# A change to a kernel

A Trainium2 kernel in raw Bass. Each change is traced through the code before it is run; then its result is given, and at the end why.

## The inputs

From the reference program:

~~~python
kernel_name = 'mk_xattn_seq_d1_seqx_r8_61e8bb'
~~~

The reference program's inputs, by name, type and shape:

~~~text
x: float32 [8, 256, 256]
ctx_2048: float32 [8, 1601, 256]
mask_BxS2_bf1: bool [8, 1601]
L0_xattn_ln1_w: float32 [256]
L0_xattn_ln1_b: float32 [256]
L0_xattn_q_w: float32 [256, 256]
L0_xattn_q_b: float32 [256]
L0_xattn_k_w: float32 [256, 256]
L0_xattn_k_b: float32 [256]
L0_xattn_v_w: float32 [256, 256]
L0_xattn_v_b: float32 [256]
L0_xattn_cproj_w: float32 [256, 256]
L0_xattn_cproj_b: float32 [256]
L0_xattn_ln2_w: float32 [256]
L0_xattn_ln2_b: float32 [256]
L0_xattn_fc_w: float32 [256, 1024]
L0_xattn_fc_b: float32 [1024]
L0_xattn_proj_w: float32 [1024, 256]
L0_xattn_proj_b: float32 [256]
~~~

## The kernel

This version passes the check below. Parts that the changes do not touch are left out, as marked.

~~~python
from contextlib import ExitStack
import numpy as np
import concourse.bass as bass
from concourse import mybir
F32 = mybir.dt.float32
F32R = mybir.dt.float32r
BF16 = mybir.dt.bfloat16
U8 = mybir.dt.uint8
I32 = mybir.dt.int32
ALU = mybir.AluOpType
ACT = mybir.ActivationFunctionType
AX = mybir.AxisListType
P = 128
B, LQ, LK, D = 8, 256, 1601, 256
H, HD = 16, 16
INNER = 4 * D
KC = D // P
TOK = B * LQ // P
QT = LQ // P
KT = -(-LK // P)
KP = KT * P
TAIL = LK - (KT - 1) * P
HG = 4
SLOTS = H // HG
HM = P // HD
VW = HD + 1
NT = [3, 3, 3, 4]
CH = len(NT)
T0 = [sum(NT[:c]) for c in range(CH)]
# ... lines 30 to 35 stand in the diff
MASKROW, MAXROW = 3 * HD, 3 * HD + 1
KROWS = MAXROW + 1
SCALE = 1.0 / float(np.sqrt(HD))
# ... lines 39 to 41 left out
TG = 512
NTG = B * LQ // TG
# ... lines 44 to 99 stand in the diff
def build(nc, x, ctx_t, mask, w_kv, w_qc, fc, pj, cols, rows, ident, out):
    stack = ExitStack()
    with stack:
        def sb(name, shape, dt, where=stack):
            return where.enter_context(nc.sbuf_tensor(name, shape, dt))
# ... lines 105 to 111 stand in the diff
        S = stack.enter_context(nc.psum_tensor("S", [P, 4, 512], F32))
        O = stack.enter_context(nc.psum_tensor("O", [P, 2, 512], F32))
        MB = stack.enter_context(nc.psum_tensor("MB", [P, 512], F32))
        XB = stack.enter_context(nc.psum_tensor("XB", [P, 512], F32))
        KB = O[:, 1, :]
# ... lines 117 to 126 left out
        rs1 = sb("rs1", [P, 4, TOK], F32)
# ... lines 128 to 131 left out
        mx = sb("mx", [P, 2, QT, BLK], F32R)
        mxp = sb("mxp", [P, QT, HG, 4], F32)
        mrow = sb("mrow", [P, 2, QT * BLK], F32)
        ot = sb("ot", [P, QBLK, BLK], F32)
# ... lines 136 to 142 stand in the diff
        bv_s, bc_s, pjb_s = (rows_s[:, i, :] for i in range(3))
        mid = ExitStack()
        kst = sb("kst", [P, SLOTS, NJ, KP], F32R, mid)
        qst = sb("qst", [P, SLOTS, NJ, LQ], F32R, mid)
        kst_d, qst_d = kst[:].bitcast(F32), qst[:].bitcast(F32)
        mid.close()
        last = ExitStack()
        g = sb("g", [P, 2, TG], F32, last)
        g_hi = sb("g_hi", [P, NI, TG], F32R, last)
        g_lo = sb("g_lo", [P, NI, TG], F32R, last)
# ... lines 153 to 159 stand in the diff
        mk_f = pr[0:B, 2:4, :].rearrange("p a n -> p (a n)")[:, 0:LK]
# ... lines 161 to 174 stand in the diff
        fc_hi = sb("fc_hi", [P, KC, INNER], F32R, late)
        fc_lo = sb("fc_lo", [P, KC, INNER], F32R, late)
# ... lines 177 to 187 left out
        v_out, q_out = sem("v_out"), sem("q_out")
        mask_out, some_out, some_in, ones_in, mlpw_in, xagain_in = map(
            sem, ("mask_out", "some_out", "some_in", "ones_in", "mlpw_in", "xagain_in"))
        pads_set, w_split, mask_steps = map(sem, ("pads_set", "w_split", "mask_steps"))
        hi_done, lo_done, kh_done, qh_done, ql_done = map(sem, ("hi_done", "lo_done", "kh_done", "qh_done", "ql_done"))
        ln_steps, ln_root = sem("ln_steps"), sem("ln_root")
# ... lines 194 to 197 left out
        kb_ready, kb_taken, mb_ready, mb_taken, xb_ready, xb_taken = map(
            sem, ("kb_ready", "kb_taken", "mb_ready", "mb_taken", "xb_ready", "xb_taken"))
# ... lines 200 to 229 left out
        first = section("first")
        whole = section("whole")
# ... lines 232 to 237 left out
        XA_VAR = 4 * QT + 1
        XB0 = XA_VAR + 5
        XB_VAR = XB0 + 2 * (TOK - 2 * QT) + 1
        def failed(eng):
            eng.wait_ge(flag_done, 1)
# ... lines 243 to 249 stand in the diff
            for g_ in halves:
                r0, h0 = g_ * HALF, HG * (s % 2) + NJ * g_
                eng.dma_start(kst_d[r0:r0 + 2 * HD, s, :, 0:LK], rows_of[:, h0:h0 + NJ, 0:LK]).then_inc(s_.slot_in[s], 16)
                eng.dma_start(kst_d[r0 + 2 * HD:r0 + 3 * HD, s, :, 0:LK], rows_of[0:HD, h0:h0 + NJ, 0:LK]
                              ).then_inc(s_.slot_in[s], 16)
# ... lines 255 to 268 left out
        def first_fill(eng, b, s, halves=range(2)):
            eng.wait_ge(q_out, 32 * (b + 1))
            k_landed(eng, UK * b + CH * (s // 2 + 1))
            if b == 0:
                eng.wait_ge(mask_out, 16)
                eng.wait_ge(ones_in, 16 * 6)
            else:
                eng.wait_ge(first.scores_done, STEPS * (b - 1) + KT * (s + 1))
            fill(eng, first, b, s, halves)
        @block.sync
        def _(sp):
            def store_k(b, mt, c):
                u, t, n = UK * b + CH * mt + c, T0[c] * P, NK[c]
                sp.wait_ge(kb_taken, k_use(b, mt, c) + 1)
                sp.dma_start(k_scr[b, mt, :, :, t:t + n].rearrange("r p t -> p r t"),
                             kpart[:, u % KBUF, :, 0:n].bitcast(F32)).then_inc(k_out[u % KBUF], 16)
# ... lines 285 to 294 left out
            def first_rows(b, s):
                sp.wait_ge(mrow_done, rows_use(b, s) + 1)
                send_rows(first, b, s)
            def constant_rows():
                for r0 in (0, HALF):
                    sp.dma_start(kst_d[r0 + MASKROW:r0 + MASKROW + 1, :, :, LK:KP].rearrange("p s j t -> p (s j) t"),
# ... lines 301 to 308 stand in the diff
            load_ctx(sp, 0, 1)
            load_ctx(sp, 0, 2)
            sp.dma_start(w_qc_s[:], w_qc).then_inc(wqc_in, 16)
            load_ctx(sp, 0, 3)
            sp.dma_start(hid[:, 2 * QT:TOK, :], x[2 * QT:TOK].rearrange("n p d -> p n d")).then_inc(xrest_in, 16)
# ... lines 314 to 326 left out
            first_rows(0, 0)
            first_rows(0, 1)
# ... lines 329 to 349 stand in the diff
                for t in range(TOK):
                    sp.wait_ge(s_.ob_done, t + 1)
                    sp.dma_start(out[t * P:(t + 1) * P, :], ob[:, t % 2, :]).then_inc(s_.out_done[t % 2], 16)
                for i in range(2):
                    sp.wait_ge(s_.out_done[i], 16 * TOK // 2)
            store_out(first)
            sp.wait_ge(v_out, 16 * B)
            with failed(sp):
                for s in range(SLOTS):
                    sp.sem_inc(whole.mrow_in[s], ONE)
                sp.wait_ge(pads_set, 11)
                constant_rows()
                sp.wait_ge(ones_in, 16 * 12)
                sp.dma_start(hid[:], x.rearrange("n p d -> p n d")).then_inc(xagain_in, 16)
                with sp.Fori(0, B) as b:
# ... lines 365 to 372 stand in the diff
                store_out(whole)
        @block.gpsimd
        def _(pool):
            nc.gpsimd.memset(ones[:], 1.0).then_inc(pads_set, 1)
# ... lines 377 to 399 stand in the diff
                rows_ = slice(QT * b, QT * b + QT)
                nc.gpsimd.tensor_tensor(hid[:, rows_, :], hid[:, rows_, :], bc_s.unsqueeze(1).broadcast_to([P, QT, D]),
                                        ALU.add).then_inc(xb_done, 1)
# ... lines 403 to 406 left out
            pool.wait_ge(rows_in, 16)
            x_bias(0)
# ... lines 409 to 415 stand in the diff
            pool.wait_ge(mlpw_in, 32)
# ... lines 417 to 437 left out
        def _(act):
            act.dma_start(mk_u, mask).then_inc(mask_in, 16)
            act.dma_start(cols_s[:], cols).then_inc(cols_in, 16)
            act.dma_start(rows_s[:], rows.partition_broadcast(P)).then_inc(rows_in, 16)
# ... lines 442 to 457 stand in the diff
                    act.wait_ge(s_.yt_ready, KC * c + k + 1)
# ... lines 459 to 462 left out
            def gelus(s_):
                for c in range(NTG):
# ... lines 465 to 473 left out
                    if c == 0 and s_ is first:
                        h_root(first, 1, HEAD, TOK)
            def next_ctx(b, c):
# ... lines 477 to 488 stand in the diff
            act.wait_ge(pads_set, 4)
            act.wait_ge(mask_in, 16)
            nc.scalar.activation(mk_f, mk_u, ACT.Copy).then_inc(mask_steps, 1)
# ... lines 492 to 498 left out
            first_fill(act, 0, 0, [1])
            first_fill(act, 0, 1)
# ... lines 501 to 527 stand in the diff
        @block.vector
        def _(dve):
# ... lines 530 to 558 left out
            def x_stats(n):
                nc.vector.bn_stats(st[:, n, :], hid[:, n, :]).then_inc(ln_steps, 1)
# ... lines 561 to 566 left out
            def x_normalise(b):
                for q in range(QT):
                    n = QT * b + q
                    last = nc.vector.tensor_scalar(xn[:, q, :], hid[:, n, :], mv1[:, n, 0:1], rs1[:, 2, n:n + 1],
                                                   ALU.subtract, ALU.mult)
                last.then_inc(xn_done, 1)
            def k_evac(b, mt, c):
# ... lines 574 to 577 left out
                dve.wait_ge(kb_ready, use + 1)
                nc.vector.tensor_scalar(kpart[:, i, 0, 0:n], KB[:, 0:n], bk_s[:, mt:mt + 1], None, ALU.add
                                        ).then_inc(kh_done, 1)
                dve.wait_ge(kh_done, u + 1)
# ... lines 582 to 598 stand in the diff
                    last = nc.vector.tensor_scalar(xT[:, k, :], XB[:, k * LQ:(k + 1) * LQ], ln1_w[:, k:k + 1],
                                                   ln1_b[:, k:k + 1], ALU.mult, ALU.add)
                last.then_inc(xb_taken, 1)
            def q_evac(b, use):
                dve.wait_ge(some_in, 16)
                dve.wait_ge(xb_ready, use + 1)
# ... lines 605 to 615 left out
            def max_evac(b, s, j, kb, mb):
# ... lines 617 to 628 stand in the diff
                    dve.wait_ge(mb_taken, mb + 1)
                    dve.wait_ge(kb_taken, kb + 1)
# ... lines 631 to 638 left out
            def take_o(b, s):
                n = SLOTS * b + s
                if n > 0:
                    dve.wait_ge(good_steps, n + 1)
                    dve.wait_ge(first.att_filled, n)
                dve.wait_ge(first.o_ready, n + 1)
                turn_o().then_inc(first.o_taken, 1)
# ... lines 646 to 656 left out
            def divide(b, s):
                n = SLOTS * b + s
                dve.wait_ge(first.o_taken, n + 1)
                if n >= 2:
                    dve.wait_ge(first.att_done, n // 2)
                quotient(first, n, s)
                if s % 2 == 1:
                    dve.wait_ge(first.att_filled, n + 1)
                    turn_att(s).then_inc(first.att_done, 1)
# ... lines 666 to 670 left out
            def hidden(b, use):
                rows_ = slice(QT * b, QT * b + QT)
                dve.wait_ge(xb_done, b + 1)
                dve.wait_ge(xb_ready, use + 1)
                nc.vector.tensor_tensor(hid[:, rows_, :], XB[:, :].rearrange("p (q d) -> p q d", q=QT), hid[:, rows_, :],
                                        ALU.add).then_inc(xb_taken, 1)
                dve.wait_ge(xb_taken, use + 1)
                h_stats(first, b)
# ... lines 679 to 683 left out
            def rs_rows(r, t0, t1):
                return [r[:, i, t0:t1] for i in range(4)]
# ... lines 686 to 714 left out
            def mlp(s_):
                for c in range(NTG):
# ... lines 717 to 733 left out
                    for t in range(TT):
# ... lines 735 to 738 left out
                        nc.vector.tensor_tensor(ob[:, n % 2, :], O[:, n % 2, 0:D], pjb_s, ALU.add).then_inc(s_.ob_half, 1)
# ... lines 740 to 747 stand in the diff
            nc.vector.memset(mx[:].bitcast(F32), 0.0).then_inc(mx_zeroed, 1)
            nc.vector.memset(att[:], 0.0).then_inc(att_zeroed, 1)
            dve.wait_ge(x_in, 16)
            for n in range(2 * QT):
                x_stats(n)
            x_moments(0, 2 * QT, 2 * QT)
# ... lines 754 to 832 stand in the diff
                    for i, (q, k, w) in enumerate(ALLKEYS):
# ... lines 834 to 869 left out
        def _(pe):
            def product3(dst, w, m):
                terms = [(a, c) for (wh, wl), (mh, ml) in zip(w, m) for a, c in ((wh, mh), (wh, ml), (wl, mh))]
                for i, (a, c) in enumerate(terms):
                    last = nc.tensor.matmul(dst, a, c, start=i == 0, stop=i == len(terms) - 1)
                return last
            def bank_free(taken, uses):
                if uses > 0:
                    pe.wait_ge(taken, uses)
            def k_unit(b, mt, c):
                n, cut = NKE[c], slice(mt * P, (mt + 1) * P)
                if mt == 0:
# ... lines 882 to 895 stand in the diff
                for k in range(KC):
                    for q in range(QT):
                        last = nc.tensor.transpose(XB[:, k * LQ + q * P:k * LQ + (q + 1) * P],
                                                   xn[:, q, k * P:(k + 1) * P], idn[:])
                last.then_inc(xb_ready, 1)
            def q_unit(use):
                bank_free(xb_taken, use)
                for mt in range(2):
                    for k in range(KC):
                        last = nc.tensor.matmul(XB[:, mt * LQ:(mt + 1) * LQ], w_qc_s[:, 0, k, mt * P:(mt + 1) * P],
                                                xT[:, k, :], start=k == 0, stop=k == KC - 1)
                last.then_inc(xb_ready, 1)
# ... lines 908 to 921 left out
            def score_products(s, kt, n):
                for j in range(NJ):
                    for g_ in range(2):
                        rows_ = slice(g_ * HALF, g_ * HALF + KROWS)
                        last = nc.tensor.matmul(S[:, 2 * (n % 2) + g_, j * LQ:(j + 1) * LQ],
# ... lines 927 to 936 stand in the diff
                s, kt = divmod(n, KT)
                if kt == 0:
                    pe.wait_ge(first.mrow_in[s], ROWS_IN * (b + 1))
                if STEPS * b + n >= 2:
                    pe.wait_ge(first.exp_done, STEPS * b + n - 1)
                score_products(s, kt, n).then_inc(first.scores_done, 1)
# ... lines 943 to 953 stand in the diff
                for q in range(QT):
                    for k in range(KC):
                        last = nc.tensor.matmul(XB[:, q * D:(q + 1) * D], attT[:, k, q * P:(q + 1) * P],
                                                w_qc_s[:, 1, k, :], start=k == 0, stop=k == KC - 1)
                return last
            def cproj(b, use):
                pe.wait_ge(first.att_done, SLOTS // 2 * (b + 1))
                bank_free(xb_taken, use)
                cproj_products().then_inc(xb_ready, 1)
# ... lines 963 to 979 left out
            def mlp(s_):
                for c in range(NTG):
# ... lines 982 to 997 left out
                    for t in range(TT):
# ... lines 999 to 1004 left out
                        for i in range(NI):
# ... lines 1006 to 1008 left out
                            for m, (w, v) in enumerate(((g_hi, pj_hi), (g_hi, pj_lo), (g_lo, pj_hi))):
                                last = nc.tensor.matmul(O[:, n % 2, 0:D], w[:, i, cut], v[:, i, :],
                                                        start=i == 0 and m == 0, stop=i == NI - 1 and m == 2)
                        last.then_inc(s_.pj_ready, 1)
            pe.sem_inc(whole.exp_done, ONE)
# ... lines 1014 to 1075 stand in the diff
                pe.wait_ge(whole.slot_in[s], 16 * (FILLS + 1) * (b + 1))
                for h in range(HG):
# ... lines 1078 to 1083 left out
            with failed(pe):
                pe.wait_ge(again_zeroed, 1)
                with pe.Fori(0, B) as b:
                    for s in range(SLOTS):
                        all_maxima(SLOTS * b + s, b, s)
                        pe.wait_ge(whole.mrow_in[s], ONE + ROWS_IN * (b + 1))
                        for kt in range(KT):
                            n = KT * s + kt
                            pe.wait_ge(whole.exp_done, STEPS * b + n + ONE)
                            score_products(s, kt, n).then_inc(whole.scores_done, 1)
# ... lines 1094 to 1100 stand in the diff
                    cproj_products().then_inc(x_ready, 1)
# ... lines 1102 to 1138 left out
~~~

## The check

Each version is built for the chip and then run in the instruction-level simulator with its race detector on. The run must end, and the outputs must be finite and agree with the reference within bounds. A version can fail by a data race, a semaphore race, a deadlock, NaN or inf, wrong values, a read of memory that it has not written, or a refusal by the build. The simulator fills memory that was never written with NaN and refuses most reads of bytes that still belong to an earlier tile. The race detector takes semaphore waits and drains, with what follows from them, as order. Queue order serves between TensorE's matmuls and transposes, except in the row-tile case below; on another engine it does not order a compute instruction's write after an earlier compute instruction's read, whatever the distance. It also counts as data races, when nothing orders them, two engines on one PSUM bank and 32-partition quadrant, reads included; two matmuls from different row tiles of one tiling mode into one bank and quadrant; and two Pool instructions in which different Q7 cores both read or both write the same 16 partitions, the cores being counted from each operand's start partition. A wait on an engine's compute instruction covers its earlier compute instructions. Most reads of SBUF or PSUM bytes last written under another tensor's name are refused, padding included.

## Change 1, to the kernel above

~~~diff
--- before.py
+++ after.py
@@ -30,6 +30,7 @@
 NK = [min(LK, (T0[c] + NT[c]) * P) - T0[c] * P for c in range(CH)]
 NKE = [n + n % 2 for n in NK]
 NKM = max(NKE)
+CTX = LK + LK % 2
 CHUNK = [c for c in range(CH) for _ in range(NT[c])]
 HALF = P // 2
 NJ = HG // 2
@@ -44,56 +45,51 @@
 TT = TG // P
 NI = INNER // P
 QG = HG * LQ
-PBUF = 4
+PBUF = 6
 STEPS = SLOTS * KT
-PAIRS = STEPS // 2
+QUADS = STEPS // 4
 SAMPLE = 256
 KBUF = 4
 CTX_AT = [24, 28, 32, 36]
-K_AT = {0: (0, 0), 2: (0, 1), 4: (0, 2), 6: (0, 3), 8: (1, 0), 10: (1, 1), 12: (1, 2), 14: (1, 3)}
-V_AT = {0: 0, 1: 1, 6: 2, 7: 3, 9: 4, 11: 5, 12: 6, 13: 7, 15: 8, 16: 9, 18: 10, 20: 11, 22: 12}
-MAX_AT = {3: (0, 2, 0), 5: (0, 2, 1), 9: (0, 3, 0), 11: (0, 3, 1),
-          15: (1, 0, 0), 17: (1, 0, 1), 21: (1, 1, 0), 23: (1, 1, 1)}
-DIV_AT = {1: SLOTS - 1, 8: 0, 14: 1, 21: 2}
-CPROJ_AT, XT_AT, Q_AT = 3, 4, 5
-XSUMS_AT = {6 + i: 2 * QT + i for i in range(TOK - 2 * QT)}
-YN_AT, YT_AT = 13, 16
-STRADDLE = (7, 20)
+K_AT = {0: (0, 0), 1: (0, 1), 3: (0, 2), 4: (0, 3), 5: (1, 0), 7: (1, 1), 8: (1, 2), 10: (1, 3)}
+V_AT = {0: 0, 5: 1, 6: 2, 9: 3, 10: 4, 11: 5, 12: 6}
+MAX_AT = {1: (0, 2, 0), 2: (0, 2, 1), 5: (0, 3, 0), 6: (0, 3, 1),
+          8: (1, 0, 0), 9: (1, 0, 1), 11: (1, 1, 0), 12: (1, 1, 1)}
+CPROJ_AT, XT_AT, Q_AT = 1, 2, 3
+STRADDLE = {0: 2, 3: 3, 10: 1}
+XSUMS_AT = {3 + i: (2 * QT + 2 * i, 2 * QT + 2 * i + 1) for i in range(TOK // 2 - QT)}
+YN_AT, YT_AT = 8, 9
 BLK = 32
 QBLK = LQ // BLK
-HEAD_K = [(mt, c) for mt in range(2) for c in range(CH)]
-HEAD_MAX = [(s, j) for s in range(2) for j in range(NJ)]
+KV = -(-KT // 2)
+HEAD_K = ["k00", "k01", "k02", "k03", "k10", "k11", "k12", "k13", "m00", "m01", "m10", "m11"]
+HEAD_MAX = ["m00", "m01", "m10", "m11"]
+HEAD_X = ["v0", "xt", "q", "v1", "v2", "v3", "v4", "v5", "v6"]
 class Section:
     pass
-def kb_pairs(b):
-    return sorted([p for p in K_AT if b + 1 < B] + [p for p, (d, _, _) in MAX_AT.items() if b + d < B])
-def mb_pairs(b):
-    return sorted(p for p, (d, _, _) in MAX_AT.items() if b + d < B)
-def xb_pairs(b):
-    return sorted(([CPROJ_AT] if b > 0 else []) + ([XT_AT, Q_AT] + list(V_AT) if b + 1 < B else []))
-def uses_before(head, pairs, b, p):
-    return head + sum(len(pairs(i)) for i in range(b)) + sum(q < p for q in pairs(b))
-KB_HEAD = len(HEAD_K) + len(HEAD_MAX)
-MB_HEAD = len(HEAD_MAX)
-XB_HEAD = KT + 2
-def kb_use(b, p):
-    return uses_before(KB_HEAD, kb_pairs, b, p)
-def mb_use(b, p):
-    return uses_before(MB_HEAD, mb_pairs, b, p)
-def xb_use(b, p):
-    return uses_before(XB_HEAD, xb_pairs, b, p)
-def pair_of(table, what):
-    return [p for p, w in table.items() if w == what][0]
-XB_END = XB_HEAD + sum(len(xb_pairs(b)) for b in range(B))
-MB_END = MB_HEAD + sum(len(mb_pairs(b)) for b in range(B))
-KB_END = KB_HEAD + sum(len(kb_pairs(b)) for b in range(B))
-HEAD_X = ["v0", "v1", "v2", "xt", "q"] + [f"v{t}" for t in range(3, KT)]
+def max_quads(b):
+    return [j for j, (d, _, _) in MAX_AT.items() if b + d < B]
+def k_quads(b):
+    return list(K_AT) if b + 1 < B else []
+def x_quads(b):
+    return ([CPROJ_AT] if b > 0 else []) + ([XT_AT, Q_AT] + list(V_AT) if b + 1 < B else [])
+def uses_before(head, quads, b, j):
+    return head + sum(len(quads(i)) for i in range(b)) + sum(q < j for q in quads(b))
+def mb_use(b, j):
+    return uses_before(len(HEAD_MAX), max_quads, b, j)
+def xb_use(b, j):
+    return uses_before(len(HEAD_X), x_quads, b, j)
+def kb_use_max(b, j):
+    return uses_before(len(HEAD_K), max_quads, b, j) + uses_before(0, k_quads, b, j)
+def kb_use_k(b, j):
+    return uses_before(len(HEAD_K), max_quads, b, j + 1) + uses_before(0, k_quads, b, j)
+def quad_of(table, what):
+    return [j for j, w in table.items() if w == what][0]
+XB_END, MB_END, KB_END = xb_use(B, 0), mb_use(B, 0), kb_use_max(B, 0)
 def k_use(b, mt, c):
-    return HEAD_K.index((mt, c)) if b == 0 else kb_use(b - 1, pair_of(K_AT, (mt, c)))
-def v_use(b, kt):
-    return HEAD_X.index(f"v{kt}") if b == 0 else xb_use(b - 1, pair_of(V_AT, kt))
-def q_use(b):
-    return HEAD_X.index("q") if b == 0 else xb_use(b - 1, Q_AT)
+    return HEAD_K.index(f"k{mt}{c}") if b == 0 else kb_use_k(b - 1, quad_of(K_AT, (mt, c)))
+def v_use(b, i):
+    return HEAD_X.index(f"v{i}") if b == 0 else xb_use(b - 1, quad_of(V_AT, i))
 def rows_use(b, s):
     return SLOTS * b + s
 ALLKEYS = [(q, k, KP // 4) for q in range(QT) for k in range(0, KP, KP // 4)]
@@ -105,7 +101,7 @@
         def sem(name):
             return stack.enter_context(nc.semaphore(name))
         k_scr = nc.dram_tensor("k_scr", [B, 2, 2, P, KP], F32).ap()
-        v_scr = nc.dram_tensor("v_scr", [B, P, SLOTS, KT * HG * VW], F32).ap()
+        v_scr = nc.dram_tensor("v_scr", [B, P, KT, H * VW], F32).ap()
         q_scr = nc.dram_tensor("q_scr", [B, 2, 2, P, LQ], F32).ap()
         mask_scr = nc.dram_tensor("mask_scr", [B, LK], F32).ap()
         some_scr = nc.dram_tensor("some_scr", [1, B], F32).ap()
@@ -136,7 +132,7 @@
         rec = sb("rec", [P, QBLK], F32)
         att = sb("att", [P, QBLK, BLK], F32)
         attT = sb("attT", [P, KC, LQ], F32)
-        ones = sb("ones", [2, LQ], F32)
+        ones = sb("ones", [2, P], F32)
         some_b = sb("some_b", [B, 2], F32)
         ln1_w, ln1_b, ln2_w, ln2_b = (cols_s[:, 2 * i:2 * i + 2] for i in range(4))
         bq_s, bk_s, fcb_s = cols_s[:, 8:10], cols_s[:, 10:12], cols_s[:, 12:20]
@@ -153,7 +149,7 @@
         ob = sb("ob", [P, 2, D], F32, last)
         last.close()
         kst_room = sb("kst_room", [P, SLOTS * NJ * (KP + LQ)], F32)
-        vsl = sb("vsl", [P, 2, SLOTS, KT, HG * VW], F32)
+        vsl = sb("vsl", [P, 2, KT, H * VW], F32)
         pr = sb("pr", [P, PBUF, QG], F32)
         w_raw = pr[:, 0, :].rearrange("p (a k d) -> p a k d", a=2, k=KC)
         mk_u = pr[0:B, 1, :].bitcast(U8)[:, 0:LK]
@@ -161,14 +157,16 @@
         early = ExitStack()
         w_hi = sb("w_hi", [P, 2, KC, D], F32R, early)
         w_lo = sb("w_lo", [P, 2, KC, D], F32R, early)
-        c_hi = sb("c_hi", [P, CH, KC, NKM], F32R, early)
-        cT = sb("cT", [P, CH, KC, NKM], F32, early)
-        c_lo = sb("c_lo", [P, CH, KC, NKM], F32R, early)
+        c_hi = sb("c_hi", [P, KC, CTX], F32R, early)
+        cT = sb("cT", [P, KC, CTX], F32, early)
+        c_lo = sb("c_lo", [P, KC, CTX], F32R, early)
         kpart = sb("kpart", [P, KBUF, 2, NKM], F32R, early)
         qpart = sb("qpart", [P, 2, 2, LQ], F32R, early)
         xn = sb("xn", [P, QT, D], F32, early)
         early.close()
         qf, xT = xn, attT
+        def keys(t, c, n):
+            return t[:, :, T0[c] * P:T0[c] * P + n]
         late = ExitStack()
         fc_raw = sb("fc_raw", [P, KC, INNER], F32, late)
         pj_raw = sb("pj_raw", [P, NI, D], F32, late)
@@ -243,7 +241,7 @@
             return eng.If(eng.value_load(flag[0:1, 0:1], min_val=0, max_val=1) < 1)
         block = stack.enter_context(nc.Block())
         def load_ctx(eng, b, c):
-            eng.dma_start(cT[:, c, :, 0:NK[c]], ctx_t[b, :, :, T0[c] * P:T0[c] * P + NK[c]].rearrange("k p t -> p k t")
+            eng.dma_start(keys(cT, c, NK[c]), ctx_t[b, :, :, T0[c] * P:T0[c] * P + NK[c]].rearrange("k p t -> p k t")
                           ).then_inc(ctx_in[c], 16)
         def fill(eng, s_, b, s, halves=range(2)):
             rows_of = k_scr[bass.ds(b, 1), s // 2].rearrange("o r (d h) t -> (o r d) h t", h=HM)
@@ -301,8 +299,8 @@
                                  ones[0:1, 0:KP - LK].unsqueeze(1).broadcast_to([1, SLOTS * NJ, KP - LK])).then_inc(ones_in, 16)
                     sp.dma_start(kst_d[r0 + MAXROW:r0 + MAXROW + 1, :, :, :].rearrange("p s j (n t) -> p (s j n) t", t=P),
                                  ones[1:2, 0:P].unsqueeze(1).broadcast_to([1, SLOTS * NJ * KT, P])).then_inc(ones_in, 16)
-                    sp.dma_start(qst_d[r0 + MASKROW:r0 + MASKROW + 1, :, :, :].rearrange("p s j t -> p (s j) t"),
-                                 ones[1:2, 0:LQ].unsqueeze(1).broadcast_to([1, SLOTS * NJ, LQ])).then_inc(ones_in, 16)
+                    sp.dma_start(qst_d[r0 + MASKROW:r0 + MASKROW + 1, :, :, :].rearrange("p s j (n t) -> p (s j n) t", t=P),
+                                 ones[1:2, 0:P].unsqueeze(1).broadcast_to([1, SLOTS * NJ * QT, P])).then_inc(ones_in, 16)
             sp.dma_start(w_raw, w_kv).then_inc(wkv_in, 16)
             load_ctx(sp, 0, 0)
             sp.dma_start(hid[:, 0:2 * QT, :], x[0:2 * QT].rearrange("n p d -> p n d")).then_inc(x_in, 16)
@@ -329,21 +327,22 @@
             for b in range(B):
                 first_fill(sp, b, 3)
                 if b + 1 < B:
-                    for c in range(3):
-                        store_k(b + 1, 0, c)
+                    store_k(b + 1, 0, 0)
+                    store_k(b + 1, 0, 1)
                 first_rows(b, 2)
                 if b + 1 < B:
+                    store_k(b + 1, 0, 2)
                     store_q(b + 1)
                     store_k(b + 1, 0, 3)
                     first_fill(sp, b + 1, 0)
                     store_k(b + 1, 1, 0)
-                    store_k(b + 1, 1, 1)
                 first_rows(b, 3)
                 if b + 1 < B:
+                    store_k(b + 1, 1, 1)
+                    first_fill(sp, b + 1, 1)
                     store_k(b + 1, 1, 2)
-                    first_fill(sp, b + 1, 1)
+                    first_rows(b + 1, 0)
                     store_k(b + 1, 1, 3)
-                    first_rows(b + 1, 0)
                     first_fill(sp, b + 1, 2)
                     first_rows(b + 1, 1)
             def store_out(s_):
@@ -365,8 +364,9 @@
                     sp.wait_ge(whole.h_steps, ONE + b)
                     for s in range(SLOTS):
                         fill(sp, whole, b, s)
-                        sp.dma_start(vsl[:, 0, s, :, :].rearrange("p t w -> p (t w)"),
-                                     v_scr[bass.ds(b, 1), :, s, :].rearrange("o p w -> (o p) w")).then_inc(whole.slot_in[s], 16)
+                        sp.dma_start(vsl[:, 0, :, s * HG * VW:(s + 1) * HG * VW],
+                                     v_scr[bass.ds(b, 1), :, :, s * HG * VW:(s + 1) * HG * VW].rearrange("o p t w -> (o p) t w")
+                                     ).then_inc(whole.slot_in[s], 16)
                     for s in range(SLOTS):
                         sp.wait_ge(max_taken, ONE + USES * (SLOTS * b + s + 1))
                         send_rows(whole, b, s)
@@ -377,23 +377,23 @@
             pool.wait_ge(pads_set, 1)
             nc.gpsimd.memset(ones[0:1, :], -MASKED).then_inc(pads_set, 1)
             nc.gpsimd.memset(kst_d[:, :, :, LK:KP], 0.0).then_inc(pads_set, 1)
-            nc.gpsimd.memset(cT[:, CH - 1, :, NK[-1]:NKM], 0.0).then_inc(pads_set, 1)
+            nc.gpsimd.memset(cT[:, :, LK:CTX], 0.0).then_inc(pads_set, 1)
             def v_pads(par, before):
                 pool.wait_ge(pads_set, before)
-                nc.gpsimd.memset(vsl[:, par].rearrange("p s t (h w) -> p (s t h) w", w=VW)[:, :, HD], 1.0).then_inc(pads_set, 1)
+                nc.gpsimd.memset(vsl[:, par].rearrange("p t (h w) -> p (t h) w", w=VW)[:, :, HD], 1.0).then_inc(pads_set, 1)
                 pool.wait_ge(pads_set, before + 1)
-                nc.gpsimd.memset(vsl[64:P, par, :, KT - 1, :], 0.0).then_inc(pads_set, 1)
+                nc.gpsimd.memset(vsl[64:P, par, KT - 1, :], 0.0).then_inc(pads_set, 1)
                 pool.wait_ge(pads_set, before + 2)
-                nc.gpsimd.memset(vsl[64:TAIL, par, :, KT - 1, :], 1.0).then_inc(pads_set, 1)
+                nc.gpsimd.memset(vsl[64:TAIL, par, KT - 1, :], 1.0).then_inc(pads_set, 1)
                 pool.wait_ge(pads_set, before + 3)
             def c_high(b, c):
                 pool.wait_ge(ctx_in[c], 16 * (b + 1))
                 n = NKE[c]
-                nc.gpsimd.tensor_copy(c_hi[:, c, :, 0:n], cT[:, c, :, 0:n]).then_inc(hi_done, 1)
+                nc.gpsimd.tensor_copy(keys(c_hi, c, n), keys(cT, c, n)).then_inc(hi_done, 1)
             def c_low(b, c):
                 pool.wait_ge(hi_done, CH * b + c + 1)
                 n = NKE[c]
-                nc.gpsimd.tensor_tensor(c_lo[:, c, :, 0:n], cT[:, c, :, 0:n], c_hi[:, c, :, 0:n].bitcast(F32),
+                nc.gpsimd.tensor_tensor(keys(c_lo, c, n), keys(cT, c, n), keys(c_hi, c, n).bitcast(F32),
                                         ALU.subtract).then_inc(lo_done, 1)
             def x_bias(b):
                 pool.wait_ge(xn_done, b + 1)
@@ -409,7 +409,7 @@
             for b in range(1, B):
                 for c in range(CH):
                     pool.wait_ge(kb_ready, k_use(b - 1, 1, c) + 1)
-                    pool.wait_ge(xb_ready, v_use(b - 1, T0[c] + NT[c] - 1) + 1)
+                    pool.wait_ge(xb_ready, v_use(b - 1, (T0[c] + NT[c] - 1) // 2) + 1)
                     c_high(b, c)
                     c_low(b, c)
                 x_bias(b)
@@ -442,16 +442,16 @@
             act.dma_start(idn[:], ident).then_inc(idn_in, 16)
             def high(c):
                 act.wait_ge(ctx_in[c], 16)
-                nc.scalar.activation(c_hi[:, c, :, 0:NKE[c]], cT[:, c, :, 0:NKE[c]], ACT.Copy).then_inc(hi_done, 1)
+                nc.scalar.activation(keys(c_hi, c, NKE[c]), keys(cT, c, NKE[c]), ACT.Copy).then_inc(hi_done, 1)
             def x_root(t0, t1, steps):
                 act.wait_ge(ln_steps, steps)
                 nc.scalar.activation(rs1[:, 1, t0:t1], rs1[:, 0, t0:t1], ACT.Sqrt).then_inc(ln_root, 1)
             def h_root(s_, i, t0, t1):
                 act.wait_ge(s_.var_done, i + 1)
                 nc.scalar.activation(rs[:, 1, t0:t1], rs[:, 0, t0:t1], ACT.Sqrt).then_inc(s_.root_done, 1)
-            def exponential(s_, b, n):
+            def exponential(s_, b, n, buf):
                 act.wait_ge(s_.scores_done, STEPS * b + n + 1)
-                nc.scalar.activation(pr[:, n % PBUF, :], S[:, 2 * (n % 2):2 * (n % 2) + 2, :]
+                nc.scalar.activation(pr[:, buf, :], S[:, 2 * (n % 2):2 * (n % 2) + 2, :]
                                      .rearrange("p a n -> p (a n)"), ACT.Exp).then_inc(s_.exp_done, 1)
             def y_t(s_, c):
                 for k in range(KC):
@@ -477,12 +477,12 @@
                 act.wait_ge(lo_done, CH * (b - 1) + c + 1)
                 load_ctx(act, b, c)
             def store_v(b):
-                act.wait_ge(xb_taken, v_use(b, KT - 1) + 1)
-                act.dma_start(v_scr[b], vsl[:, b % 2].rearrange("p s t w -> p s (t w)")).then_inc(v_out, 16)
+                act.wait_ge(xb_taken, v_use(b, KV - 1) + 1)
+                act.dma_start(v_scr[b], vsl[:, b % 2]).then_inc(v_out, 16)
             def load_mlp():
                 k_landed(act, UK * B)
                 act.wait_ge(q_out, 32 * B)
-                act.wait_ge(xb_taken, v_use(B - 1, KT - 1) + 1)
+                act.wait_ge(xb_taken, v_use(B - 1, KV - 1) + 1)
                 act.dma_start(fc_raw[:], fc).then_inc(mlpw_in, 16)
                 act.dma_start(pj_raw[:], pj).then_inc(mlpw_in, 16)
             act.wait_ge(cols_in, 16)
@@ -501,27 +501,25 @@
             first_fill(act, 0, 2)
             for b in range(B):
                 for n in range(STEPS):
-                    if n == 10 and b == 0:
-                        store_v(0)
+                    if n == 10:
+                        store_v(b)
                     if n in CTX_AT and b + 2 < B:
                         next_ctx(b + 2, CTX_AT.index(n))
-                    if n == 48 and b + 1 < B:
-                        store_v(b + 1)
-                    if n == 44 and b + 2 == B:
+                    if n == 4 and b + 1 == B:
                         load_mlp()
-                    if b == 0 and n == 40:
+                    if b == 0 and n == 46:
                         x_root(2 * QT, TOK, XB_VAR)
                     if b == B - 1 and n == 20:
                         h_root(first, 0, 0, HEAD)
-                    if b == B - 1 and n == 2 * YT_AT + 4:
+                    if b == B - 1 and n == 4 * YT_AT + 6:
                         act.wait_ge(mlpw_lo, 2)
                         y_t(first, 0)
-                    exponential(first, b, n)
+                    exponential(first, b, n, (STEPS * b + n) % PBUF)
             gelus(first)
             with failed(act):
                 with act.Fori(0, B) as b:
                     for n in range(STEPS):
-                        exponential(whole, b, n)
+                        exponential(whole, b, n, n % PBUF)
                 h_root(whole, 0, 0, TOK)
                 y_t(whole, 0)
                 gelus(whole)
@@ -582,17 +580,19 @@
                 nc.vector.scalar_tensor_tensor(out=kpart[:, i, 1, 0:n], in0=KB[:, 0:n], scalar=bk_s[:, mt:mt + 1],
                                                in1=kpart[:, i, 0, 0:n].bitcast(F32), op0=ALU.add, op1=ALU.subtract
                                                ).then_inc(kb_taken, 1)
-            def v_evac(b, kt):
-                m = TAIL if kt == KT - 1 else P
-                if kt == 0:
+            def v_evac(b, i):
+                tiles = slice(2 * i, min(2 * i + 2, KT))
+                m, n = (P, 2) if i < KV - 1 else (TAIL, 1)
+                if i == 0:
                     dve.wait_ge(pads_set, 7 if b == 0 else 10)
                     if b >= 2:
                         dve.wait_ge(v_out, 16 * (b - 1))
-                dve.wait_ge(xb_ready, v_use(b, kt) + 1)
+                dve.wait_ge(xb_ready, v_use(b, i) + 1)
                 nc.vector.tensor_tensor(
-                    vsl[0:m, b % 2, :, kt, :].rearrange("p s (h w) -> p s h w", w=VW)[:, :, :, 0:HD],
-                    XB[0:m, 0:D].rearrange("p (s h d) -> p s h d", s=SLOTS, d=HD),
-                    bv_s[0:m, :].rearrange("p (s h d) -> p s h d", s=SLOTS, d=HD), ALU.add).then_inc(xb_taken, 1)
+                    vsl[0:m, b % 2, tiles, :].rearrange("p t (h w) -> p t h w", w=VW)[:, :, :, 0:HD],
+                    XB[0:m, 0:n * D].rearrange("p (t h d) -> p t h d", t=n, d=HD),
+                    bv_s[0:m, :].rearrange("p (h d) -> p h d", d=HD).unsqueeze(1).broadcast_to([m, n, H, HD]),
+                    ALU.add).then_inc(xb_taken, 1)
             def xt_evac(use):
                 dve.wait_ge(xb_ready, use + 1)
                 for k in range(KC):
@@ -617,12 +617,12 @@
                 dve.wait_ge(mx_zeroed, 1)
                 if j == 0 and SLOTS * b + s >= 2:
                     dve.wait_ge(mrow_done, SLOTS * b + s - 1)
+                dve.wait_ge(kb_ready, kb + 1)
+                nc.vector.tensor_reduce(mx[:, s % 2, :, NJ + j], KB.rearrange("p (q k) -> p q k", q=QT), AX.X, ALU.max,
+                                        negate=True).then_inc(kb_taken, 1)
                 dve.wait_ge(mb_ready, mb + 1)
                 nc.vector.tensor_reduce(mx[:, s % 2, :, j], MB[:, :].rearrange("p (q k) -> p q k", q=QT), AX.X, ALU.max,
                                         negate=True).then_inc(mb_taken, 1)
-                dve.wait_ge(kb_ready, kb + 1)
-                nc.vector.tensor_reduce(mx[:, s % 2, :, NJ + j], KB.rearrange("p (q k) -> p q k", q=QT), AX.X, ALU.max,
-                                        negate=True).then_inc(kb_taken, 1)
                 if j == NJ - 1:
                     if b > 0 or s >= 2:
                         dve.wait_ge(first.mrow_in[(s + 2) % SLOTS], ROWS_IN * (b if s < 2 else b + 1))
@@ -740,8 +740,6 @@
                         dve.wait_ge(s_.ob_half, n + 1)
                         nc.vector.tensor_tensor(ob[:, n % 2, :], ob[:, n % 2, :], hid[:, n, :], ALU.add
                                                 ).then_inc(s_.ob_done, 1)
-            def head(kt):
-                v_evac(0, kt)
             mask_rows()
             nc.vector.memset(good[:], 1.0).then_inc(good_steps, 1)
             nc.vector.memset(O[:, 0, 0:LQ], 0.0).then_inc(o_zeroed, 1)
@@ -754,79 +752,83 @@
             dve.wait_ge(cols_in, 16)
             dve.wait_ge(rows_in, 16)
             k_evac(0, 0, 0)
-            head(0)
+            newton(rs_rows(rs1, 0, 2 * QT), ln_steps, XA_VAR, ln_root, 1)
             k_evac(0, 0, 1)
-            head(1)
-            newton(rs_rows(rs1, 0, 2 * QT), ln_steps, XA_VAR, ln_root, 1)
+            x_normalise(0)
+            v_evac(0, 0)
+            xt_evac(HEAD_X.index("xt"))
             k_evac(0, 0, 2)
-            head(2)
-            x_normalise(0)
+            q_evac(0, HEAD_X.index("q"))
             k_evac(0, 0, 3)
-            xt_evac(HEAD_X.index("xt"))
-            q_evac(0, HEAD_X.index("q"))
             for c in range(CH):
                 k_evac(0, 1, c)
-                head(3 + c)
-            head(7)
-            max_evac(0, 0, 0, len(HEAD_K), 0)
-            head(8)
-            max_evac(0, 0, 1, len(HEAD_K) + 1, 1)
-            head(9)
-            head(10)
-            max_evac(0, 1, 0, len(HEAD_K) + 2, 2)
-            head(11)
-            max_evac(0, 1, 1, len(HEAD_K) + 3, 3)
-            head(12)
-            def units(b, p):
+                v_evac(0, 1 + c)
+            max_evac(0, 0, 0, HEAD_K.index("m00"), HEAD_MAX.index("m00"))
+            v_evac(0, 5)
+            max_evac(0, 0, 1, HEAD_K.index("m01"), HEAD_MAX.index("m01"))
+            v_evac(0, 6)
+            max_evac(0, 1, 0, HEAD_K.index("m10"), HEAD_MAX.index("m10"))
+            max_evac(0, 1, 1, HEAD_K.index("m11"), HEAD_MAX.index("m11"))
+            def x_units(b, i):
                 more = b + 1 < B
-                if p in MAX_AT and b + MAX_AT[p][0] < B:
-                    d, s, j = MAX_AT[p]
-                    max_evac(b + d, s, j, kb_use(b, p), mb_use(b, p))
-                if p in K_AT and more:
-                    k_evac(b + 1, *K_AT[p])
-                if p in V_AT and more:
-                    v_evac(b + 1, V_AT[p])
-                if p == CPROJ_AT and b > 0:
-                    hidden(b - 1, xb_use(b, p))
-                if p == XT_AT and more:
-                    xt_evac(xb_use(b, p))
-                if p == Q_AT and more:
-                    q_evac(b + 1, xb_use(b, p))
-                if p in DIV_AT and (b > 0 or p > 1):
-                    divide(b - 1 if p == 1 else b, DIV_AT[p])
-            def norms(b, p):
-                if p == 1 and b + 1 < B:
+                if i in V_AT and more:
+                    v_evac(b + 1, V_AT[i])
+                if i == CPROJ_AT and b > 0:
+                    hidden(b - 1, xb_use(b, i))
+                if i == XT_AT and more:
+                    xt_evac(xb_use(b, i))
+                if i == Q_AT and more:
+                    q_evac(b + 1, xb_use(b, i))
+            def norms(b, i):
+                if i == 1 and b + 1 < B:
                     x_normalise(b + 1)
-                if b == 0 and p in XSUMS_AT:
-                    if p == 6:
+                if b == 0 and i in XSUMS_AT:
+                    if i == 3:
                         dve.wait_ge(xrest_in, 16)
-                    x_stats(XSUMS_AT[p])
-                if b == 0 and p == 18:
+                    for n in XSUMS_AT[i]:
+                        x_stats(n)
+                if b == 0 and i == 9:
                     x_moments(2 * QT, TOK, XB0 + TOK - 2 * QT)
-                if b == 0 and p == 24:
+                if b == 0 and i == 12:
                     newton(rs_rows(rs1, 2 * QT, TOK), ln_steps, XB_VAR, ln_root, 2)
-                if b == B - 1 and p == 5:
+                if b == B - 1 and i == 2:
                     dve.wait_ge(first.h_steps, ONE + B - 1)
                     moments(first, 0, HEAD, 0)
-                if b == B - 1 and p == 12:
+                if b == B - 1 and i == 6:
                     newton(rs_rows(rs, 0, HEAD), first.rstd_steps, HEAD, first.root_done, 1)
-                if b == B - 1 and p == YN_AT:
+                if b == B - 1 and i == YN_AT:
                     dve.wait_ge(mlpw_lo, 1)
                     normalise(first, 0)
-                if b == B - 1 and p == YT_AT + 4:
+                if b == B - 1 and i == YT_AT + 2:
                     y_high(first, 0)
             for b in range(B):
-                for p in range(PAIRS):
-                    if p == 7:
+                for i in range(QUADS):
+                    if i in MAX_AT and b + MAX_AT[i][0] < B:
+                        d, s, j = MAX_AT[i]
+                        max_evac(b + d, s, j, kb_use_max(b, i), mb_use(b, i))
+                    if i not in STRADDLE:
+                        x_units(b, i)
+                    if i in K_AT and b + 1 < B:
+                        k_evac(b + 1, *K_AT[i])
+                    if i == 0 and b > 0:
+                        take_o(b - 1, 3)
+                    if i == 3:
                         take_o(b, 0)
-                    if p == 20:
+                    if i == 6:
+                        take_o(b, 1)
+                    if i == 10:
                         take_o(b, 2)
-                    units(b, p)
-                    if p == 13:
-                        take_o(b, 1)
-                    if p == 0 and b > 0:
-                        take_o(b - 1, 3)
-                    norms(b, p)
+                    if i in STRADDLE:
+                        x_units(b, i)
+                    if i == 0 and b > 0:
+                        divide(b - 1, 3)
+                    if i == 3:
+                        divide(b, 0)
+                    if i == 6:
+                        divide(b, 1)
+                    if i == 10:
+                        divide(b, 2)
+                    norms(b, i)
             mlp(first)
             def all_maxima(n, s):
                 for h in range(HG):
@@ -882,14 +884,16 @@
                     pe.wait_ge(lo_done, CH * b + c + 1)
                 bank_free(kb_taken, k_use(b, mt, c))
                 product3(KB[:, 0:n], [(w_hi[:, 0, k, cut], w_lo[:, 0, k, cut]) for k in range(KC)],
-                         [(c_hi[:, c, k, 0:n], c_lo[:, c, k, 0:n]) for k in range(KC)]).then_inc(kb_ready, 1)
-            def v_unit(b, kt):
-                c, m = CHUNK[kt], TAIL if kt == KT - 1 else P
-                cut = slice((kt - T0[c]) * P, (kt - T0[c]) * P + m)
-                pe.wait_ge(lo_done, CH * b + c + 1)
-                bank_free(xb_taken, v_use(b, kt))
-                product3(XB[0:m, 0:D], [(c_hi[:, c, k, cut], c_lo[:, c, k, cut]) for k in range(KC)],
-                         [(w_hi[:, 1, k, :], w_lo[:, 1, k, :]) for k in range(KC)]).then_inc(xb_ready, 1)
+                         [(keys(c_hi, c, n)[:, k], keys(c_lo, c, n)[:, k]) for k in range(KC)]).then_inc(kb_ready, 1)
+            def v_unit(b, i):
+                bank_free(xb_taken, v_use(b, i))
+                for t, kt in enumerate(range(2 * i, min(2 * i + 2, KT))):
+                    c, m = CHUNK[kt], TAIL if kt == KT - 1 else P
+                    cut = slice(kt * P, kt * P + m)
+                    pe.wait_ge(lo_done, CH * b + c + 1)
+                    last = product3(XB[0:m, t * D:(t + 1) * D], [(c_hi[:, k, cut], c_lo[:, k, cut]) for k in range(KC)],
+                                    [(w_hi[:, 1, k, :], w_lo[:, 1, k, :]) for k in range(KC)])
+                last.then_inc(xb_ready, 1)
             def xt_unit(b, use):
                 pe.wait_ge(xn_done, b + 1)
                 bank_free(xb_taken, use)
@@ -927,10 +931,11 @@
                                                 kst[rows_, s, j, kt * P:(kt + 1) * P], qst[rows_, s, j, :],
                                                 start=True, stop=True)
                 return last
-            def value_products(par, s, kt, n):
+            def value_products(par, s, kt, buf):
                 for h in range(HG):
-                    last = nc.tensor.matmul(O[32 * h:32 * h + VW, 0, 0:LQ], vsl[:, par, s, kt, h * VW:(h + 1) * VW],
-                                            pr[:, n % PBUF, h * LQ:(h + 1) * LQ],
+                    last = nc.tensor.matmul(O[32 * h:32 * h + VW, 0, 0:LQ],
+                                            vsl[:, par, kt, (HG * s + h) * VW:(HG * s + h + 1) * VW],
+                                            pr[:, buf, h * LQ:(h + 1) * LQ],
                                             start=kt == 0, stop=kt == KT - 1, skip_group_check=True)
                 return last
             def scores(b, n):
@@ -943,11 +948,11 @@
             def values(b, n):
                 s, kt = divmod(n, KT)
                 if n == 0:
-                    pe.wait_ge(xb_taken, v_use(b, KT - 1) + 1)
+                    pe.wait_ge(xb_taken, v_use(b, KV - 1) + 1)
                 if kt == 0 and SLOTS * b + s > 0:
                     pe.wait_ge(first.o_taken, SLOTS * b + s)
                 pe.wait_ge(first.exp_done, STEPS * b + n + 1)
-                last = value_products(b % 2, s, kt, n)
+                last = value_products(b % 2, s, kt, (STEPS * b + n) % PBUF)
                 if kt == KT - 1:
                     last.then_inc(first.o_ready, 1)
             def cproj_products():
@@ -1014,62 +1019,58 @@
             pe.wait_ge(w_split, 2)
             pe.wait_ge(idn_in, 16)
             k_unit(0, 0, 0)
+            k_unit(0, 0, 1)
             v_unit(0, 0)
-            k_unit(0, 0, 1)
-            v_unit(0, 1)
+            xt_unit(0, HEAD_X.index("xt"))
             k_unit(0, 0, 2)
-            v_unit(0, 2)
-            k_unit(0, 0, 3)
-            xt_unit(0, HEAD_X.index("xt"))
             pe.wait_ge(wqc_in, 16)
             q_unit(HEAD_X.index("q"))
+            k_unit(0, 0, 3)
             for c in range(CH):
                 k_unit(0, 1, c)
-                v_unit(0, 3 + c)
-            v_unit(0, 7)
-            max_unit(0, 0, 0, len(HEAD_K), 0)
-            v_unit(0, 8)
-            max_unit(0, 0, 1, len(HEAD_K) + 1, 1)
-            v_unit(0, 9)
-            v_unit(0, 10)
-            max_unit(0, 1, 0, len(HEAD_K) + 2, 2)
-            v_unit(0, 11)
-            max_unit(0, 1, 1, len(HEAD_K) + 3, 3)
-            v_unit(0, 12)
+                v_unit(0, 1 + c)
+            max_unit(0, 0, 0, HEAD_K.index("m00"), HEAD_MAX.index("m00"))
+            v_unit(0, 5)
+            max_unit(0, 0, 1, HEAD_K.index("m01"), HEAD_MAX.index("m01"))
+            v_unit(0, 6)
+            max_unit(0, 1, 0, HEAD_K.index("m10"), HEAD_MAX.index("m10"))
+            max_unit(0, 1, 1, HEAD_K.index("m11"), HEAD_MAX.index("m11"))
             pe.wait_ge(o_zeroed, 1)
-            def units(b, p):
+            def x_units(b, i):
                 more = b + 1 < B
-                if p in MAX_AT and b + MAX_AT[p][0] < B:
-                    d, s, j = MAX_AT[p]
-                    max_unit(b + d, s, j, kb_use(b, p), mb_use(b, p))
-                if p in K_AT and more:
-                    k_unit(b + 1, *K_AT[p])
-                if p in V_AT and more:
-                    v_unit(b + 1, V_AT[p])
-                if p == CPROJ_AT and b > 0:
-                    cproj(b - 1, xb_use(b, p))
-                if p == XT_AT and more:
-                    xt_unit(b + 1, xb_use(b, p))
-                if p == Q_AT and more:
-                    q_unit(xb_use(b, p))
-                if b == B - 1 and p == YT_AT:
+                if i in V_AT and more:
+                    v_unit(b + 1, V_AT[i])
+                if i == CPROJ_AT and b > 0:
+                    cproj(b - 1, xb_use(b, i))
+                if i == XT_AT and more:
+                    xt_unit(b + 1, xb_use(b, i))
+                if i == Q_AT and more:
+                    q_unit(xb_use(b, i))
+                if b == B - 1 and i == YT_AT:
                     pe.wait_ge(mb_taken, MB_END)
-                    pe.wait_ge(xb_taken, xb_use(b, p))
+                    pe.wait_ge(xb_taken, xb_use(b, i))
                     turn_y(first, 0)
             for b in range(B):
-                for p in range(PAIRS):
-                    for n in (2 * p, 2 * p + 1):
-                        scores(b, n)
-                    before = [(b, n - 2) if n >= 2 else (b - 1, STEPS + n - 2) for n in (2 * p, 2 * p + 1)]
-                    if p in STRADDLE:
-                        values(*before[0])
-                        units(b, p)
-                        values(*before[1])
-                    else:
-                        units(b, p)
-                        if before[0][0] >= 0:
-                            for of_batch, n in before:
-                                values(of_batch, n)
+                for i in range(QUADS):
+                    n = 4 * i
+                    if i in MAX_AT and b + MAX_AT[i][0] < B:
+                        d, s, j = MAX_AT[i]
+                        max_unit(b + d, s, j, kb_use_max(b, i), mb_use(b, i))
+                    scores(b, n)
+                    scores(b, n + 1)
+                    if i not in STRADDLE:
+                        x_units(b, i)
+                    if i in K_AT and b + 1 < B:
+                        k_unit(b + 1, *K_AT[i])
+                    scores(b, n + 2)
+                    scores(b, n + 3)
+                    for m in range(4):
+                        if STRADDLE.get(i) == m:
+                            x_units(b, i)
+                        if n + m >= 2:
+                            values(b, n + m - 2)
+                        elif b > 0:
+                            values(b - 1, STEPS + n + m - 2)
             values(B - 1, STEPS - 2)
             mlp(first)
             def all_maxima(n, b, s):
@@ -1094,7 +1095,7 @@
                             pe.wait_ge(whole.exp_done, STEPS * b + n + 1 + ONE)
                             if kt == 0:
                                 pe.wait_ge(whole.o_taken, ONE + SLOTS * b + s)
-                            last = value_products(0, s, kt, n)
+                            last = value_products(0, s, kt, n % PBUF)
                         last.then_inc(whole.o_ready, 1)
                     pe.wait_ge(whole.att_done, ONE + SLOTS // 2 * b + SLOTS // 2)
                     pe.wait_ge(x_taken, ONE + b)
~~~

### Trace

**1. The diff in order.**
- Tables: CTX = 1602, PBUF 4→6, 13 QUADS replace 26 PAIRS; new K_AT, V_AT, MAX_AT, STRADDLE and use counters.
- v_scr and vsl become tile-major; ones shrinks to 128 columns; cT, c_hi, c_lo become [P, 2, 1602] with `keys`.
- SP: qst constant rows in two blocks; store_k, fill and rows reordered; `whole` V load restrided.
- Pool: pads, c_high, c_low, and the xb_ready wait per tile pair.
- ACT: pr index argument, store_v at n = 10, load_mlp at n = 4 of the last batch, x_root and y_t moved.
- DVE: v_evac takes two tiles; max_evac reads KB first; head and loop rewritten.
- PE: v_unit fills both halves of XB; head and loop rewritten.

**2. Space.** pr grows 8192 bytes. The three c tensors shrink from 14400 to 12816 each (4752 less), and ones loses 512. Net +2928.
The visible large parts are kst_room 61440, vsl 28288, pr 24576, early 3·4096 + 38448 + 14400 + 2048 = 67184, hid 16384 (from its use), w_qc_s 4096, rows_s 3072, attT 2048, att and ot 2048 together, and idn, ones, mx, mrow 2048 together: 211184. The small tensors seen or implied add about 1300, giving about 212480 against about 208 KiB. Lines 117 to 126 and 128 to 131 are left out, so the total cannot be closed. It is tight and stays a risk.

**3. Early and late overlap.** fc_raw, pj_raw, fc_hi and fc_lo are 8192 bytes each; pj_hi and pj_lo, declared in omitted lines, are presumably the same. That makes 49152, while w and c now end near 46640, so these six reach about 2500 bytes into kpart, which they did not before. Can a pj write land before a K store has read kpart? load_mlp issues its DMAs only after `k_landed(act, UK * B)`, and Pool's split follows `pool.wait_ge(mlpw_in, 32)`. The stores have landed by then. c_hi and w_hi are last read before `v_use(B - 1, KV - 1)` is taken, which is also awaited.

**4. keys.** For c = 3: start 1152, n = 450, end 1602 = CTX. For c = 0..2, n = 384 and chunks do not overlap. Column 1601 is zeroed by `cT[:, :, LK:CTX]`, and ACT waits pads_set 4.
Overwriting chunk c needs all its V readers finished: chunk 1 holds tiles 3..5, read by units 1 and 2, and the wait is on 5//2 = 2. Chunk 0 waits on unit 1, chunk 2 on 4, chunk 3 on 6. All covered.

**5. v_unit and v_evac.** Tile t writes XB columns t·256..t·256+255, 512 fp32 in all, one bank. The second group's start clears the bank's written bits, but the Trainium skill's PSUM page says bits and not data are cleared, and the first group is already complete. The evacuation output [m, n, 16, 16], the PSUM input and the zero-step bias agree in shape, with three free dimensions as the old operands had; only one input is in PSUM. Unit 6 uses tile 12 alone with 65 rows. Pool's pads of rows 65..127 and column 16 are untouched.

**6. XB and KB counters.** Head on PE: k00 k01 v0 xt k02 q k03, then k1c with v1..v4, m00 v5 m01 v6 m10 m11. DVE has the same order, matching HEAD_X and HEAD_K.
In the loop both engines do max, then K; `kb_use_k` counts max up to j inclusive. X quads 0,1,2,3,5,6,9..12 are distinct, so numbering by quad is right. KB before MB in max_evac changes only the order of the two reductions, with their ready waits and taken increments.

**7. Six pr buffers.** exp g waits only for scores g. Does that imply values g−6 are finished? In the quad at n, scores n..n+3 precede values n−2..n+1; the previous quad issued values through n−3. For g = n+3 the need is n−3: exactly met, since a wait on PE covers its earlier instructions. STEPS = 52 is not a multiple of 6, but the index is `(STEPS * b + n) % PBUF` on both engines. In `whole` values n−1 precede scores n, so the n % 6 restart is harmless.

**8. STRADDLE and o_taken.** Quad 3: values 10, 11, 12, then q_unit at m = 3, then values 13 waiting on o_taken; DVE does take_o(b,0), then q_evac. Quad 10: value 38 at m = 0, V unit, 39. Quad 0: 50, 51 of b−1, V unit, value 0. Quad 6 ends on 25, so slot 2 starts in the next quad. No cycle appears. Because PE issues the quad-0 V unit after b−1's last values, the vsl write of the same parity is ordered behind those reads.

**9. v_out.** v_evac(2) in batch 1 waits 16, from store_v(0) at batch 0, n = 10. Could store_v(1) also be in flight? PE's quad-1 cproj waits for that evacuation, and ACT reaches n = 10 only after scores issued later. The wait meets one set of increments only.

**10. attT, which is also xT, and xn.** divide(b−1,3) fills attT in quad 0, cproj reads in quad 1, xt_evac writes in quad 2 after xt_unit, q_unit reads in quad 3, and divide(b,1) writes in quad 6 after q_evac saw q_unit finish. In the head, `x_normalise(0)` follows newton with k_evac between them; its `kh_done` wait covers newton's last DVE write.

**11. SP order.** first_fill(b+1,0) needs 13 scores (quad 3), q and k03 (quad 4); its maxima come in quad 8. first_fill(b+1,1) follows k11 in quad 7; maxima in 11 and 12. first_rows(b,2) follows quad 2 and is needed at score 26, quad 6; first_rows(b,3) follows quad 6 and is needed at quad 9. k10 in quad 5 reuses the buffer of k00, stored earlier. Nothing waits backwards.

**12. ACT waits.** next_ctx(b+2) at n = 24 needs lo(b+1), whose readers of batch b ended in batch b−1. x_root at n = 46 follows x_moments in quad 9 and feeds newton in quad 12. Last batch: normalise quad 8, turn_y quad 9, y_t at n = 42, y_high quad 11. mlpw loads at n = 4 leave Pool time, with no loop back. PE's final value step and the mlp head lie in omitted lines; the loop still stops at value 49 as before.

**13. Remaining layouts.** qst rows: 8·2 blocks of 128 = 16·128, source ones[1]. vsl slices (4s+h)·17 match the 68-wide slot loads and v_scr. The shapes agree.

**14. Weighing.** No race, cycle or wrong index was found. The riskiest new access is exp into a six-deep pr, closed by `act.wait_ge(s_.scores_done, STEPS * b + n + 1)` together with PE's issue order. The open risk is the build refusing for space, close to the limit. A pass is the likelier result.

Verdict before the run: it passes the check (chance of passing: 77 in 100).

### Result

The version passed the check. It also gave the right result on a Trainium2 chip.

## Why change 1 passed

A near version failed with a data race:

~~~text
RaceCondition: Single-core race (core 0)
READ(pr) without proper synchronization with prior op WRITE(pr) which is Activation instruction #100, but this READ is only synchronized with Activation instructions through #99.
Prior Instruction I-1624 : ACT Activation wait:S[first_scores_done]>=55 out=[dt.float32@pr_set+2048:[[6144, 128], [1, 1024]]] in=[dt.float32@S_set:[[2048, 128], [1, 1024]], 0, 1, 0] func=ActivationFunctionType.Exp  update:S[first_exp_done]++1
[cut]
~~~

From that version to this one (the hunks that bear on the fault; one other is left out):

~~~diff
--- before.py
+++ after.py
@@ -450,7 +450,7 @@
                 act.wait_ge(s_.var_done, i + 1)
                 nc.scalar.activation(rs[:, 1, t0:t1], rs[:, 0, t0:t1], ACT.Sqrt).then_inc(s_.root_done, 1)
-            def exponential(s_, b, n):
+            def exponential(s_, b, n, buf):
                 act.wait_ge(s_.scores_done, STEPS * b + n + 1)
-                nc.scalar.activation(pr[:, n % PBUF, :], S[:, 2 * (n % 2):2 * (n % 2) + 2, :]
+                nc.scalar.activation(pr[:, buf, :], S[:, 2 * (n % 2):2 * (n % 2) + 2, :]
                                      .rearrange("p a n -> p (a n)"), ACT.Exp).then_inc(s_.exp_done, 1)
             def y_t(s_, c):
@@ -515,10 +515,10 @@
                         act.wait_ge(mlpw_lo, 2)
                         y_t(first, 0)
-                    exponential(first, b, n)
+                    exponential(first, b, n, (STEPS * b + n) % PBUF)
             gelus(first)
             with failed(act):
                 with act.Fori(0, B) as b:
                     for n in range(STEPS):
-                        exponential(whole, b, n)
+                        exponential(whole, b, n, n % PBUF)
                 h_root(whole, 0, 0, TOK)
                 y_t(whole, 0)
@@ -932,9 +932,9 @@
                                                 start=True, stop=True)
                 return last
-            def value_products(par, s, kt, n):
+            def value_products(par, s, kt, buf):
                 for h in range(HG):
                     last = nc.tensor.matmul(O[32 * h:32 * h + VW, 0, 0:LQ],
                                             vsl[:, par, kt, (HG * s + h) * VW:(HG * s + h + 1) * VW],
-                                            pr[:, n % PBUF, h * LQ:(h + 1) * LQ],
+                                            pr[:, buf, h * LQ:(h + 1) * LQ],
                                             start=kt == 0, stop=kt == KT - 1, skip_group_check=True)
                 return last
@@ -953,5 +953,5 @@
                     pe.wait_ge(first.o_taken, SLOTS * b + s)
                 pe.wait_ge(first.exp_done, STEPS * b + n + 1)
-                last = value_products(b % 2, s, kt, n)
+                last = value_products(b % 2, s, kt, (STEPS * b + n) % PBUF)
                 if kt == KT - 1:
                     last.then_inc(first.o_ready, 1)
~~~

The easiest break is the batch boundary of `pr`. ACT's exp waits only for its own scores, so a buffer may be refilled only if PE issued its last reader before those scores.

Within a quad starting at n, scores through n+3 precede values n−2..n+1, so values only through n−3 are already issued. Six buffers cover that exactly, provided the index runs on across batches: `(STEPS * b + n) % PBUF`, on ACT and in `values`.

The near version used `n % PBUF`. STEPS is 52, and 52 % 6 = 4, so reuse shrank to four steps at the boundary. Its message names the exp waiting `>=55`: batch 1, n = 2, at `pr_set+2048`, buffer 2. Step 50 of batch 0 also used buffer 2 (50 % 6), and PE issues its values after scores 52 to 55. Score 55 waits exp_done 54, one exp short of the named write, which fits "only synchronized with Activation instructions through #99". The read is likely `values(0, 50)`; the message is cut before naming it.

With the global index, step 54 takes buffer 0, last read by step 48, issued in the preceding quad. The old kernel was safe with `n % PBUF` because 52 is a multiple of 4. The deciding rule, that between engines only semaphore waits and drains, with what follows from them, count as order, is stated under The check; the counts come from the code.

The trace in hindsight. The forecast was right. Step 7 decided it: it found that 52 is no multiple of 6, that the need is "exactly met", and that the running index is used on both engines; the near version's race is that very place. Step 2's sum could not be closed because declarations are left out; the successful build settles that doubt. Step 3 guessed the sizes of pj_hi and pj_lo, and step 12 left PE's last value step to omitted lines; the pass supports both without showing the lines. Step 7's claim for `whole`, that values n−1 precede scores n, follows from the printed loop.

To carry over. When a ring's depth changes, check whether the step count per outer iteration is a multiple of the new depth, or whether writer and reader both index by the running step; then compare the reuse distance at the boundary with the last reader issued before the producer's wait is met.
